# A change to a kernel

A Trainium2 kernel in raw Bass. Each change is traced through the code before it is run; then its result is given, and at the end why.

## The inputs

From the reference program:

~~~python
kernel_name = 'mk_sandwich_d1_jaxref_r4_ad9cb4'
~~~

The reference program's inputs, by name, type and shape:

~~~text
L0_attn_x: float32 [8, 1024, 256]
L0_attn_W_DQ: float32 [256, 64]
L0_attn_W_UQ: float32 [64, 256]
L0_attn_W_QR: float32 [64, 128]
L0_attn_W_DKV: float32 [256, 64]
L0_attn_W_UK: float32 [64, 256]
L0_attn_W_UV: float32 [64, 256]
L0_attn_W_KR: float32 [256, 8]
L0_attn_W_O: float32 [256, 256]
L0_ffn_integration_weight: float32 [256]
L0_ffn_mu: float32 [256]
L0_ffn_router_w1: float32 [256, 64]
L0_ffn_router_b1: float32 [64]
L0_ffn_router_w2: float32 [64, 8]
L0_ffn_router_b2: float32 [8]
L0_ffn_halt_w1: float32 [256, 64]
L0_ffn_halt_b1: float32 [64]
L0_ffn_halt_w2: float32 [64, 1]
L0_ffn_halt_b2: float32 [1]
L0_ffn_expert_w1: float32 [8, 512, 64]
L0_ffn_expert_b1: float32 [8, 64]
L0_ffn_expert_w2: float32 [8, 64, 768]
L0_ffn_expert_b2: float32 [8, 768]
L0_ffn_shared_w1: float32 [512, 64]
L0_ffn_shared_b1: float32 [64]
L0_ffn_shared_w2: float32 [64, 768]
L0_ffn_shared_b2: float32 [768]
L0_ffn_shared_weight: float32 []
L0_ffn_refine_w1: float32 [256, 512]
L0_ffn_refine_b1: float32 [512]
L0_ffn_refine_w2: float32 [512, 256]
L0_ffn_refine_b2: float32 [256]
~~~

## The kernel

This version passes the check below. Parts that the changes do not touch are left out, as marked.

~~~python
from contextlib import ExitStack
import numpy as np
import concourse.bass as bass
from concourse import mybir
F32 = mybir.dt.float32
F32R = mybir.dt.float32r
F16 = mybir.dt.float16
BF16 = mybir.dt.bfloat16
F8 = mybir.dt.float8e4
ALU = mybir.AluOpType
ACT = mybir.ActivationFunctionType
P = 128
BATCH, SEQ, D = 8, 1024, 256
TOKENS = BATCH * SEQ
TILES = SEQ // P
HEADS, HEAD, ROPE_DIM = 16, 16, 8
# ... lines 17 to 20 left out
QK_UP = 16.0
PV_LAG = 3
PROB_SETS = 4
BLOCK = 512
BT = BLOCK // P
# ... lines 26 to 32 stand in the diff
    qk_scale = 1.0 / np.sqrt(float(dh + dr))
    exp_hi = float(np.exp(CLIP * qk_scale))
    exp_lo = float(np.exp(-CLIP * qk_scale))
    exp_scale = float(qk_scale / QK_UP ** 2)
    BLOCKS = 3
    K_ORDER, Q_ORDER = (0, 0, 1), (0, 1, 0)
    STACK_DMAS = 4 * BLOCKS
    SCRATCH_DMAS = 6
# ... lines 41 to 56 left out
        for t, (kind, half, i) in PROJECTION.items():
            job_at[(b - 1) * STEPS + t] = (kind, b, half, i)
        for t, (kind, half, i) in OUTPUT.items():
            job_at[(b + 1) * STEPS + t] = (kind, b, half, i)
    jobs = [job_at[t] for t in sorted(job_at)]
    number = {job: n for n, job in enumerate(jobs)}
    ON_ACT = ("XT", "LAT", "KH", "QH", "V", "OT", "OR")
    ON_DVE = ("XT", "LAT", "KR", "QR", "KH", "QH", "OT")
    act_value = {job: n + 1 for n, job in enumerate([job for job in jobs if job[0] in ON_ACT])}
    dve_value = {job: n + 1 for n, job in enumerate([job for job in jobs if job[0] in ON_DVE])}
    TICKS = range(-2 * STEPS, ALL_STEPS + STEPS)
    with ExitStack() as ctx:
        def sb(name, shape, dt=F32):
            return ctx.enter_context(nc.sbuf_tensor(name, shape, dt))
        def sem(name):
# ... lines 72 to 96 stand in the diff
        v = sb("v", [P, 2, TILES, heads, dh + 1])
        probs = sb("probs", [P, PROB_SETS, 4, 512])
        acc_sb = sb("acc_sb", [P, 2, 512])
# ... lines 100 to 106 stand in the diff
        moments = sb("moments", [P, 3, TILES])
        x_mean = sb("x_mean", [P, TILES])
# ... lines 109 to 116 left out
        k_rope_dram = nc.dram_tensor("k_rope_scratch", (2, 2, dr, SEQ), F16, kind="Internal").ap()
        raw = probs[:].rearrange("p s u n -> p (s u n)")
# ... lines 119 to 126 stand in the diff
        cleared = sem("cleared")
        weights_ready = sem("weights_ready")
# ... lines 129 to 133 left out
        job_done = sem("job_done")
        act_evac = sem("act_evac")
        dve_evac = sem("dve_evac")
# ... lines 137 to 140 left out
        scratch_written = sem("scratch_written")
# ... lines 142 to 150 left out
        y_rstd_ready = sem("y_rstd_ready")
# ... lines 152 to 160 stand in the diff
            sp.dma_start(x_in[:], x_v[0]).then_inc(x_loaded, 16)
# ... lines 162 to 169 stand in the diff
                sp.dma_start(dst, src).then_inc(weights_in, 16)
            sp.wait_ge(cleared, 1)
            sp.dma_start(raw_kr[:, :, 0:dr], w_dram["W_KR"].rearrange("(k p) n -> p k n", p=P)).then_inc(weights_in, 16)
# ... lines 173 to 209 left out
            for w in range(-1, BATCH + 1):
# ... lines 211 to 217 left out
                if after + 1 < BATCH:
                    sp.wait_ge(job_done, number[("XT", after, 1, 1)] + 1)
                    sp.dma_start(x_in[:], x_v[after + 1]).then_inc(x_loaded, 16)
                if 0 <= before:
                    store_rows(before, 1)
                if after < BATCH:
                    write_scratch(after, 1)
# ... lines 225 to 231 stand in the diff
            pool.memset(tri[:], exp_hi)
            pool.memset(half_neg[:], -0.5).then_inc(cleared, 1)
            pool.wait_ge(cleared, 1)
            pool.memset(v[:, :, :, :, dh:dh + 1], 1.0)
            pool.affine_select(out=tri[:], in_=tri[:], compare_op=ALU.is_ge, fill=0.0, base=0,
                               pattern=[[0, 4], [1, P]], channel_multiplier=-1).then_inc(cleared, 1)
# ... lines 238 to 265 left out
            for w in range(-2, BATCH + 1):
# ... lines 267 to 277 left out
                    add_residual(before, 1)
# ... lines 279 to 284 stand in the diff
        def _(act):
            def read_out(job):
                kind, b, half, i = job
                src = psum[:, WORK_BANK + number[job] % 2, :]
                act.wait_ge(job_done, number[job] + 1)
                if kind == "XT":
                    if (b, half) != (0, 0):
                        pb, ph = (b, 0) if half else (b - 1, 1)
                        act.wait_ge(job_done, number[("LAT", pb, ph, 0)] + 1)
                    dst = xn_t[:, 0, i]
                if kind == "LAT":
# ... lines 296 to 302 stand in the diff
                    dst = kq_parts[:, 0 if kind == "KH" else 1, 0, i, :]
                if kind == "V":
# ... lines 305 to 346 left out
        def _(dve):
# ... lines 348 to 352 left out
            last.then_inc(weights_ready, 1)
            dve.wait_ge(weights_ready, 1)
# ... lines 355 to 362 stand in the diff
            last.then_inc(weights_ready, 1)
            dve.wait_ge(weights_ready, 2)
# ... lines 365 to 406 left out
            def read_out(job):
# ... lines 408 to 417 left out
                if kind == "QR":
# ... lines 419 to 422 left out
                    dve.tensor_tensor(dst[:], src, table[:, cols], ALU.mult).then_inc(dve_evac, 1)
                    return
# ... lines 425 to 431 stand in the diff
                if kind == "OT":
                    hi, lo = attn_t[:, 0, i].bitcast(F32), attn_t[:, 1, i]
                dve.wait_ge(act_evac, act_value[job])
                dve.tensor_tensor(lo, src, hi, ALU.subtract).then_inc(dve_evac, 1)
# ... lines 436 to 458 left out
            def y_normalize(b, half):
                dve.wait_ge(y_rstd_ready, 2 * b + half + 1)
                for t in range(4):
# ... lines 462 to 471 stand in the diff
                if tick - 2 in job_at and job_at[tick - 2][0] in ON_DVE:
# ... lines 473 to 489 left out
        def _(pe):
# ... lines 491 to 494 left out
            def product(out, w_hi, w_lo, x_hi, x_lo, start, stop):
                pe.matmul(out, w_hi, x_hi, start=start, stop=False)
                pe.matmul(out, w_lo, x_hi, start=False, stop=False)
                return pe.matmul(out, w_hi, x_lo, start=False, stop=stop)
# ... lines 499 to 505 left out
            def run(job):
# ... lines 507 to 513 left out
                if kind in ("KR", "LAT"):
                    w = w_kr if kind == "KR" else w_latent
                    out = bank[0:40] if kind == "KR" else bank
                    for k in range(2):
                        pe.wait_ge(dve_evac, dve_value[("XT", b, half, k)])
                        last = product(out, w[:, 0, k, :], w[:, 1, k, :], xn_t[:, 0, k], xn_t[:, 1, k], k == 0, k == 1)
# ... lines 520 to 535 stand in the diff
                        last = pe.transpose(bank[:, 128 * t:128 * t + 128], attn[:, 4 * half + t, 128 * i:128 * i + 128], ident[:])
# ... lines 537 to 576 left out
            for tick in TICKS:
# ... lines 578 to 583 left out
                for gci in range(ALL_ACCS):
                    if last_tick(gci) + PV_LAG + 1 == tick:
# ... lines 586 to 600 stand in the diff
    first_unit = {g: BT * i for i, g in enumerate(groups)}
# ... lines 602 to 619 left out
        kind, k = beside(gi)
# ... lines 621 to 634 left out
    number = {job: n for n, job in enumerate(jobs)}
    def on_act(job):
        return job[0] in ("XT", "RT", "H", "LG", "HT") or job[0] == "SP" and job[3] % 2 == 0
    def on_dve(job):
        return job[0] in ("XT", "MT") or job[0] == "SP" and job[3] % 2 == 1
    act_value = {job: n + 1 for n, job in enumerate([job for job in jobs if on_act(job)])}
    dve_value = {job: n + 1 for n, job in enumerate([job for job in jobs if on_dve(job)])}
# ... lines 642 to 645 left out
    for job in hidden:
# ... lines 647 to 650 left out
    with ExitStack() as ctx:
        def sb(name, shape, dt=F32):
            return ctx.enter_context(nc.sbuf_tensor(name, shape, dt))
        def sem(name):
            return ctx.enter_context(nc.semaphore(name))
# ... lines 656 to 679 stand in the diff
        vs = sb("vs", [P, 2, BT, D])
        masks = sb("masks", [P, MASKS, 2, 5, BLOCK], F8)
# ... lines 682 to 684 left out
        ctx_t = sb("ctx_t", [P, 2, 4, BLOCK], F32R)
# ... lines 686 to 692 stand in the diff
        alpha = sb("alpha", [P, 2, BT, SLOTS])
        coef = sb("coef", [P, 2, 2, BT, SLOTS])
# ... lines 695 to 702 left out
        level = sb("level", [P, BT, EXPERTS, EXPERTS])
        rank = sb("rank", [P, BT, EXPERTS])
# ... lines 705 to 711 stand in the diff
        x_loaded = [sem(f"f_x_loaded{q}") for q in range(XS)]
        mu_part = sem("f_mu_part")
        xf_stored = [sem(f"f_xf_stored{q}") for q in range(XS)]
        stats_ready = sem("f_stats_ready")
        rstd_ready = sem("f_rstd_ready")
        xn_ready = sem("f_xn_ready")
        job_done = sem("f_job_done")
# ... lines 719 to 736 left out
        def act_took(eng, job):
            eng.wait_ge(act_read, act_value[job])
        def dve_took(eng, job):
            eng.wait_ge(dve_read, dve_value[job])
        def bank_read(eng, job):
# ... lines 742 to 804 stand in the diff
                if k + XS < BLOCKS:
                    sp.wait_ge(xf_stored[k % XS], 16 * (k // XS + 1))
                    sp.dma_start(xs[:, k % XS], blk_v[k + XS]).then_inc(x_loaded[k % XS], 16)
            for q in range(XS):
# ... lines 809 to 819 stand in the diff
                pool.wait_ge(stats_ready, k + 1)
                pool.tensor_tensor(rstd[:, k], veps[:], half_neg[:], ALU.pow).then_inc(rstd_ready, 1)
            def lower_parts(job):
                _, k, it, m = job
# ... lines 824 to 844 left out
                    lower_parts(job)
# ... lines 846 to 852 stand in the diff
                kind, k, it, i = job
                src = bank(job)
                job_ready(act, job)
                if kind == "XT":
                    act.activation(ctx_t[:, 0, i], src, ACT.Copy, scale=-1.0 if i < 2 else 1.0).then_inc(act_read, 1)
# ... lines 858 to 890 left out
            def gate(n, s):
# ... lines 892 to 895 left out
                act.wait_ge(slot_done, SLOTS * n + s + 1)
                act.activation(gates[:, n % 2, s, first:2 * D], psum[:, AG_BANK + s, first:2 * D], ACT.Tanh,
# ... lines 898 to 903 stand in the diff
                if item[0] == "slot":
                    _, n, s = item
# ... lines 906 to 916 left out
                if item[0] == "MT":
                    k = item[1]
                    act.wait_ge(gap_ready, k + 1)
# ... lines 920 to 948 stand in the diff
            for q in range(2):
# ... lines 950 to 965 stand in the diff
                ins.then_inc(dve_step, 1)
                dve.wait_ge(dve_step, steps_made[0])
            def x_row_stats(k):
                dve.wait_ge(x_loaded[k % XS], 16 * (k // XS + 1))
# ... lines 970 to 1058 left out
            def integrate(n):
# ... lines 1060 to 1080 left out
                else:
# ... lines 1082 to 1085 left out
                    for s in range(SLOTS):
                        last = dve.scalar_tensor_tensor(out=z, in0=q[:, s], scalar=d[s], in1=z, op0=ALU.mult, op1=ALU.add)
                        if s < SLOTS - 1:
# ... lines 1089 to 1094 stand in the diff
            x_row_stats(1)
# ... lines 1096 to 1106 left out
            for n in range(UNITS):
# ... lines 1108 to 1140 left out
                if kind == "second":
                    if t == 1:
                        shared_lower(k, 1)
                    if t == 2:
# ... lines 1145 to 1155 stand in the diff
                if number[job] >= 3:
                    bank_read(pe, jobs[number[job] - 3])
# ... lines 1158 to 1242 left out
            for item in order:
                if item[0] == "slot":
# ... lines 1245 to 1251 stand in the diff
    BLOCKS = TOKENS // BLOCK
    mean, rstd = row_scale[:, 0], row_scale[:, 1]
    BUFS, AHEAD = 6, 4
# ... lines 1255 to 1262 left out
    number = {job: n for n, job in enumerate(order)}
    act_value = {job: n + 1 for n, job in enumerate([j for j in order if j[0] != "RF"])}
    dve_value = {job: n + 1 for n, job in enumerate([j for j in order if j[0] != "H"])}
    with ExitStack() as ctx:
        def sb(name, shape, dt=F32):
            return ctx.enter_context(nc.sbuf_tensor(name, shape, dt))
# ... lines 1269 to 1275 stand in the diff
        wf2 = sb("wf2", [P, 2, MC, D], F32R)
# ... lines 1277 to 1279 left out
        raw_f1 = sb("raw_f1", [P, 2, 2 * D])
        raw_f2 = sb("raw_f2", [P, MC, D])
        xf = sb("xf", [P, AHEAD, BT, D])
        x1 = sb("x1_r", [P, BUFS, BT, D])
# ... lines 1284 to 1286 left out
        gel = sb("gel_r", [P, 2, BLOCK])
# ... lines 1288 to 1294 left out
        cleared = sem("r_cleared")
        weights_in = sem("r_weights_in")
        split_step = sem("r_split_step")
        mu_part = sem("r_mu_part")
        weights_ready = sem("r_weights_ready")
# ... lines 1300 to 1302 left out
        job_done = sem("r_job_done")
# ... lines 1304 to 1314 left out
        def bank(job):
            return psum[:, number[job] % 8, :]
# ... lines 1317 to 1324 stand in the diff
        loads += [(mu_col[:, c:c + 1], W["mu"][P * c:P * c + P].unsqueeze(1)) for c in range(2)]
# ... lines 1326 to 1412 left out
            def after(ins):
                split[0] += 1
                ins.then_inc(split_step, 1)
                dve.wait_ge(split_step, split[0])
# ... lines 1417 to 1474 left out
        def _(pe):
# ... lines 1476 to 1481 left out
            for job in order:
# ... lines 1483 to 1502 left out
                if kind == "RF":
                    pe.wait_ge(lower_made, MC * (k + 1))
                    for n in range(2):
                        t = 2 * i + n
                        rows = slice(P * t, P * t + P)
                        for m in range(MC):
                            up, low = hid[:, k % 2, 0, m, rows], hid[:, k % 2, 1, m, rows]
                            pe.matmul(out[:, D * n:D * n + D], up, wf2[:, 0, m], start=(m == 0), stop=False)
# ... lines 1511 to 1520 stand in the diff
    cos = np.repeat(np.cos(ang), 2, axis=0)
    sin = np.repeat(np.sin(ang), 2, axis=0)
# ... lines 1523 to 1525 left out
def kernel(**inputs):
# ... lines 1527 to 1533 left out
    cos, sin = rope_tables()
    spread = np.zeros((2, EXPERTS, 5, P), np.float32)
# ... lines 1536 to 1542 left out
    consts = {"ident": given("ident", np.eye(P, dtype=np.float32)), "cos": given("cos", cos), "sin": given("sin", sin),
              "spread": given("spread", spread), "lower_no": given("lower_no", np.tril(np.ones((EXPERTS, EXPERTS), np.float32), -1))}
    x = given("x", np.asarray(inputs["L0_attn_x"]).reshape(TOKENS, D))
    attn_w, ffn_w = {}, {}
    for name, a in inputs.items():
# ... lines 1548 to 1551 left out
        elif name != "L0_attn_x":
            attn_w[name[len("L0_attn_"):]] = given(name, a)
# ... lines 1554 to 1560 stand in the diff
~~~

## The check

Each version is built for the chip and then run in the instruction-level simulator with its race detector on. The run must end, and the outputs must be finite and agree with the reference within bounds. A version can fail by a data race, a semaphore race, a deadlock, NaN or inf, wrong values, a read of memory that it has not written, or a refusal by the build. The simulator fills memory that was never written with NaN and refuses most reads of bytes that still belong to an earlier tile.

## Change 1, to the kernel above

~~~diff
--- before.py
+++ after.py
@@ -26,7 +26,87 @@
 EXPERTS, HIDDEN = 8, 64
 MC = EXPERTS * HIDDEN // P
 HALF_STEP = 0.05
-def attention(nc, x_dram, consts_dram, w_dram, x1_dram):
+G3 = 3 * D
+S_ROWS = 97
+FULL = 3
+EDGE, SHARED = 3, 4
+def place(nc, start, tensors):
+    out = []
+    for name, shape, dt in tensors:
+        out.append(nc.alloc_sbuf_tensor_at(name, [P, *shape], dt, offset=start))
+        start += int(np.prod(shape)) * (2 if dt == F16 else 4)
+    return out, start
+class Late:
+    WIDTH = 14592
+    def __init__(self, nc, ctx):
+        def sb(name, shape, dt=F32):
+            return ctx.enter_context(nc.sbuf_tensor(name, shape, dt))
+        self.start = -(-nc.sbuf_base // 32) * 32
+        sb("late", [P, self.WIDTH + 8])
+        shapes = (("w1", (2, 4, 5 * P)), ("w2", (2, FULL, G3)), ("w2y", (2, G3)), ("w2z", (2, G3)), ("ws2", (2, G3)), ("wr1", (2, 2, HIDDEN)))
+        parts, end = place(nc, self.start, [(name, shape, F32R) for name, shape in shapes])
+        self.w1, self.w2, self.w2y, self.w2z, self.ws2, self.wr1 = parts
+        parts, _ = place(nc, self.start, [("raw_" + name, shape, F32) for name, shape in shapes])
+        self.raw_w1, self.raw_w2, self.raw_w2y, self.raw_w2z, self.raw_ws2, self.raw_wr1 = parts
+        assert end == self.start + 4 * self.WIDTH
+        self.ident = sb("ident", [P, P])
+        self.b1 = sb("b1", [P, 5])
+        self.halt_w2 = sb("halt_w2", [P, 1])
+        self.halt_b2 = sb("halt_b2", [P, 1])
+        self.br1 = sb("br1", [HIDDEN, 1])
+        self.wr2 = sb("wr2", [HIDDEN, EXPERTS])
+        self.br2 = sb("br2", [P, EXPERTS])
+        self.mu = sb("mu_all", [P, D])
+        self.mu_col = sb("mu_col", [P, 2])
+        self.share = sb("share", [P, 4])
+        self.spread_w = sb("spread_w", [P, 5, P], BF16)
+        self.lower_no = sb("lower_no", [P, EXPERTS, EXPERTS])
+        self.x1_stored = ctx.enter_context(nc.semaphore("x1_stored"))
+        self.split = ctx.enter_context(nc.semaphore("late_split"))
+    SPLITS = 10
+    def loads(self, W, consts, tmp):
+        out = []
+        for c in range(4):
+            rows, dst = slice(P * c, P * c + P), self.raw_w1[:, 1, c]
+            out.append((dst[:, 0:384].rearrange("p (e h) -> p e h", e=6), W["expert_w1"][1:7, rows, :].rearrange("e p h -> p e h")))
+            out.append((dst[:, 384:448], W["expert_w1"][0, rows, :]))
+            out.append((dst[:, 448:512], W["expert_w1"][7, rows, :]))
+            out.append((dst[:, 512:576], W["shared_w1"][rows]))
+            if c < 2:
+                out.append((dst[:, 576:640], W["halt_w1"][rows]))
+        for m in range(FULL):
+            out.append((self.raw_w2[:, 1, m], W["expert_w2"][2 * m + 1:2 * m + 3].rearrange("f h n -> (f h) n")))
+            out.append((self.b1[:, m:m + 1], W["expert_b1"][2 * m + 1:2 * m + 3].rearrange("f h -> (f h)").unsqueeze(1)))
+        for i, e in ((0, 0), (1, 7)):
+            out.append((self.b1[64 * i:64 * i + 64, EDGE:EDGE + 1], W["expert_b1"][e].unsqueeze(1)))
+            for r in (0, 64):
+                out.append((self.raw_w2y[r:r + 64, i], W["expert_w2"][e]))
+            out.append((self.raw_w2z[64 * i:64 * i + 64, i], W["expert_w2"][e]))
+            for r in ((64, 96), (0, 32))[i]:
+                out.append((self.raw_w2z[r:r + EXPERTS, i], W["expert_b2"]))
+            out.append((tmp[64 * i:64 * i + EXPERTS, 0:5 * P].rearrange("p (i n) -> p i n", i=5), consts["spread"][i]))
+        out += [
+            (self.b1[0:64, SHARED:SHARED + 1], W["shared_b1"].unsqueeze(1)),
+            (self.b1[64:128, SHARED:SHARED + 1], W["halt_b1"].unsqueeze(1)),
+            (self.raw_ws2[0:64, 0], W["shared_w2"]),
+            (self.raw_ws2[64:128, 0], W["shared_w2"]),
+            (self.raw_ws2[0:64, 1], W["shared_w2"]),
+            (self.raw_ws2[64:65, 1], W["shared_b2"].unsqueeze(0)),
+            (self.raw_ws2[96:97, 1], W["shared_b2"].unsqueeze(0)),
+            (self.halt_w2[64:128], W["halt_w2"]),
+            (self.halt_b2[:], W["halt_b2"].partition_broadcast(P)),
+            (self.raw_wr1[:, 1], W["router_w1"].rearrange("(k p) h -> p k h", p=P)),
+            (self.br1[:], W["router_b1"].unsqueeze(1)),
+            (self.wr2[:], W["router_w2"]),
+            (self.br2[:], W["router_b2"].partition_broadcast(P)),
+            (self.mu[:], W["mu"].partition_broadcast(P)),
+            (self.mu_col[:, 0:1], W["mu"][0:P].unsqueeze(1)),
+            (self.mu_col[:, 1:2], W["mu"][P:2 * P].unsqueeze(1)),
+            (self.share[:, 0:1], W["shared_weight"].partition_broadcast(P)),
+            (self.lower_no[:], consts["lower_no"].partition_broadcast(P)),
+        ]
+        return out
+def attention(nc, late, x_dram, consts_dram, w_dram, late_dram, x1_dram):
     dh, dr, heads = HEAD, ROPE_DIM, HEADS
     x_v = x_dram.rearrange("(b t p) d -> b p t d", p=P, t=TILES)
     x1_v = x1_dram.rearrange("(b t p) d -> b p t d", p=P, t=TILES)
@@ -72,25 +152,21 @@
             return ctx.enter_context(nc.semaphore(name))
         psum = ctx.enter_context(nc.psum_tensor("psum_a", [P, 8, 512], F32))
         ACC_BANK, WORK_BANK = 4, 6
-        ident = sb("ident_a", [P, P])
-        w_latent = sb("w_latent", [P, 2, 2, 128], F32R)
-        w_kr = sb("w_kr", [P, 2, 2, 40], F32R)
-        w_qr = sb("w_qr", [64, 2, 2, heads * dr], F32R)
-        w_q = sb("w_q", [64, 2, D], F32R)
-        w_kv = sb("w_kv", [P, 2, 2, D], F32R)
+        ident = late.ident
+        y = sb("y", [P, 4, D])
+        early, end = place(nc, late.start, (
+            ("x_in", (TILES, D), F32), ("xn_t", (2, 2, 512), F32R), ("latent_t", (2, 512), F32R), ("rope_a", (512,), F32),
+            ("rope_b", (512,), F32), ("kq_parts", (2, 2, 2, 512), F16), ("q_rope_parts", (2, 512), F16), ("cos", (SEQ,), F32),
+            ("sin", (SEQ,), F32), ("w_latent", (2, 2, 128), F32R), ("w_kr", (2, 2, 40), F32R), ("w_qr", (2, 2, heads * dr), F32R),
+            ("w_q", (2, D), F32R), ("w_kv", (2, 2, D), F32R)))
+        assert end <= late.start + 4 * late.WIDTH
+        x_in, xn_t, latent_t, rope_a, rope_b, kq_parts, q_rope_parts, cos, sin, w_latent, w_kr, w_qr, w_q, w_kv = early
+        late_raw = sb("late_raw", [P, 5 * P])
+        late_up = sb("late_up", [P, G3], F32R)
         w_o = sb("w_o", [P, 2, 2, D], F32R)
-        cos = sb("cos", [P, SEQ])
-        sin = sb("sin", [P, SEQ])
         tri = sb("tri", [P, 4, P])
-        x_in = sb("x_in", [P, TILES, D])
-        xn_t = sb("xn_t", [P, 2, 2, 512], F32R)
-        latent_t = sb("latent_t", [P, 2, 512], F32R)
-        rope_a = sb("rope_a", [P, 512])
-        rope_b = sb("rope_b", [P, 512])
         k_rope_a = sb("k_rope_a", [dr, 512])
         k_rope_b = sb("k_rope_b", [dr, 512])
-        kq_parts = sb("kq_parts", [P, 2, 2, 2, 512], F16)
-        q_rope_parts = sb("q_rope_parts", [P, 2, 512], F16)
         k_rope_parts = sb("k_rope_parts", [dr, 2, 512], F16)
         k_stack = sb("k_stack", [BLOCKS * (dh + dr), heads, SEQ], F16)
         q_stack = sb("q_stack", [BLOCKS * (dh + dr), heads, SEQ], F16)
@@ -100,7 +176,6 @@
         recip = sb("recip", [P, 2, 4, 4])
         attn = sb("attn", [P, TILES, D])
         attn_t = sb("attn_t", [P, 2, 2, 512], F32R)
-        y = sb("y", [P, 4, D])
         x_res = sb("x_res", [P, 4, D])
         x_stats = sb("x_stats", [P, TILES, 6])
         y_stats = sb("y_stats", [P, 4, 6])
@@ -119,8 +194,8 @@
         raw_kv = raw[:, 0:512].rearrange("p (f n) -> p f n", f=2)
         raw_kr = raw[:, 512:592].rearrange("p (k n) -> p k n", k=2)
         raw_latent = raw[:, 768:1024].rearrange("p (k n) -> p k n", k=2)
-        raw_qr = raw[0:64, 1024:1280].rearrange("p (f h r) -> p f h r", f=2, r=dr)
-        raw_q = raw[0:64, 1280:1536]
+        raw_qr = raw[:, 1024:1280].rearrange("p (f h r) -> p f h r", f=2, r=dr)
+        raw_q = raw[:, 1280:1536]
         raw_o = raw[:, 1536:2048].rearrange("p (k n) -> p k n", k=2)
         weights_in = sem("weights_in")
         ident_in = sem("ident_in")
@@ -152,9 +227,12 @@
         y_ready = sem("y_ready")
         sum_ready = sem("sum_ready")
         x_res_loaded = sem("x_res_loaded")
-        x1_stored = sem("x1_stored")
+        x1_stored = late.x1_stored
+        late_cleared = sem("late_cleared")
+        late_in = sem("late_in")
+        late_loads = late.loads(late_dram, consts_dram, late_raw)
         block = ctx.enter_context(nc.Block())
-        N_WEIGHTS = 10
+        N_WEIGHTS = 14
         POOL_STEPS_HALF = 5
         @block.sync
         def _(sp):
@@ -162,8 +240,10 @@
             sp.dma_start(ident[:], consts_dram["ident"]).then_inc(ident_in, 16)
             for dst, src in ((raw_latent[:, :, 0:64], w_dram["W_DQ"].rearrange("(k p) n -> p k n", p=P)),
                              (raw_latent[:, :, 64:128], w_dram["W_DKV"].rearrange("(k p) n -> p k n", p=P)),
-                             (raw_qr[:, 0], w_dram["W_QR"].rearrange("p (h r) -> p h r", r=dr)),
-                             (raw_q, w_dram["W_UQ"]),
+                             (raw_qr[0:64, 0], w_dram["W_QR"].rearrange("p (h r) -> p h r", r=dr)),
+                             (raw_qr[64:128, 0], w_dram["W_QR"].rearrange("p (h r) -> p h r", r=dr)),
+                             (raw_q[0:64], w_dram["W_UQ"]), (raw_q[64:128], w_dram["W_UQ"]),
+                             (raw_kv[0:64, 0], w_dram["W_UK"]), (raw_kv[0:64, 1], w_dram["W_UV"]),
                              (raw_kv[64:128, 0], w_dram["W_UK"]), (raw_kv[64:128, 1], w_dram["W_UV"]),
                              (raw_o, w_dram["W_O"].rearrange("(k p) n -> p k n", p=P)),
                              (cos[:], consts_dram["cos"]), (sin[:], consts_dram["sin"])):
@@ -225,7 +305,10 @@
                     sp.wait_ge(scratch_written, 16 * SCRATCH_DMAS * 2 * (after + 1))
                     for g in range(GROUPS):
                         load_stacks(after, g)
-            sp.wait_ge(x1_stored, 16 * 2 * BATCH)
+                if after == BATCH - 1:
+                    sp.wait_ge(late_cleared, 1)
+                    for dst, src in late_loads:
+                        sp.dma_start(dst, src).then_inc(late_in, 16)
         @block.gpsimd
         def _(pool):
             pool.memset(raw_kr, 0.0)
@@ -279,6 +362,15 @@
                 if 0 <= after < BATCH:
                     k_rope(after, 1)
                     q_rope(after, 1)
+                if after == BATCH - 1:
+                    pool.wait_ge(job_done, number[("V", after, 1, 1)] + 1)
+                    pool.wait_ge(act_evac, act_value[("V", after, 1, 1)])
+                    pool.wait_ge(dve_evac, dve_value[("QH", after, 1, 1)])
+                    pool.wait_ge(scratch_written, 16 * SCRATCH_DMAS * 2 * BATCH)
+                    for c in (2, 3):
+                        pool.memset(late.raw_w1[:, 1, c, 576:640], 0.0)
+                    pool.memset(late.raw_w2z[:], 0.0)
+                    pool.memset(late.raw_ws2[:, 1], 0.0).then_inc(late_cleared, 1)
                 if 0 <= after + 1 < BATCH:
                     x_scale(after + 1)
         @block.scalar
@@ -296,7 +388,8 @@
                     if (b, half) != (0, 0):
                         pb, ph = (b, 0) if half else (b - 1, 1)
                         act.wait_ge(job_done, number[("V", pb, ph, 1)] + 1)
-                    dst = latent_t[:, 0]
+                    act.activation(latent_t[0:64, 0], src[0:64], ACT.Copy)
+                    dst, src = latent_t[64:128, 1], src[64:128]
                 if kind in ("KH", "QH"):
                     if (b, half) != (0, 0):
                         act.wait_ge(scratch_written, 16 * SCRATCH_DMAS * (2 * b + half))
@@ -355,8 +448,8 @@
             shares = ((w_latent[:, 0], w_latent[:, 1], raw_latent, 1.0), (w_kr[:, 0], w_kr[:, 1], raw_kr, 1.0),
                       (w_qr[:, 0], w_qr[:, 1], raw_qr.rearrange("p f h r -> p f (h r)"), 1.0),
                       (w_q[:, 0], w_q[:, 1], raw_q, QK_UP),
-                      (w_kv[64:128, 0, 0], w_kv[64:128, 1, 0], raw_kv[64:128, 0], QK_UP),
-                      (w_kv[64:128, 0, 1], w_kv[64:128, 1, 1], raw_kv[64:128, 1], 1.0),
+                      (w_kv[:, 0, 0], w_kv[:, 1, 0], raw_kv[:, 0], QK_UP),
+                      (w_kv[:, 0, 1], w_kv[:, 1, 1], raw_kv[:, 1], 1.0),
                       (w_o[:, 0], w_o[:, 1], raw_o, 1.0))
             for hi, _, src, scale in shares:
                 last = dve.tensor_scalar(hi, src, scale, None, ALU.mult)
@@ -425,7 +518,10 @@
                 if kind == "XT":
                     hi, lo = xn_t[:, 0, i].bitcast(F32), xn_t[:, 1, i]
                 if kind == "LAT":
-                    hi, lo = latent_t[:, 0].bitcast(F32), latent_t[:, 1]
+                    dve.wait_ge(act_evac, act_value[job])
+                    dve.tensor_tensor(latent_t[64:128, 0], src[0:64], latent_t[0:64, 0].bitcast(F32), ALU.subtract)
+                    dve.tensor_tensor(latent_t[0:64, 1], src[64:128], latent_t[64:128, 1].bitcast(F32), ALU.subtract).then_inc(dve_evac, 1)
+                    return
                 if kind in ("KH", "QH"):
                     f = 0 if kind == "KH" else 1
                     hi, lo = kq_parts[:, f, 0, i, :], kq_parts[:, f, 1, i, :]
@@ -462,10 +558,53 @@
                     last = dve.tensor_scalar(y[:, t, :], y[:, t, :], y_mean[:, t:t + 1], y_rstd[:, t:t + 1],
                                              ALU.subtract, ALU.mult)
                 last.then_inc(y_ready, 1)
+            def split_late(step):
+                w1, w2, w2y, w2z, ws2, wr1 = late.w1, late.w2, late.w2y, late.w2z, late.ws2, late.wr1
+                raw_w1, raw_w2, raw_z, raw_s2, raw_r1 = late.raw_w1, late.raw_w2, late.raw_w2z, late.raw_ws2, late.raw_wr1
+                bias_rows = ((0, slice(96, 96 + EXPERTS)), (1, slice(32, 32 + EXPERTS)))
+                if step == 0:
+                    dve.wait_ge(late_in, 16 * len(late_loads))
+                    dve.tensor_scalar(late.halt_b2[:], late.halt_b2[:], 0.5, None, ALU.mult)
+                    for r in (0, 64):
+                        dve.tensor_copy(late.spread_w[r:r + EXPERTS], late_raw[r:r + EXPERTS].rearrange("p (i n) -> p i n", i=5))
+                    last = dve.tensor_copy(w2y[:], late.raw_w2y[:])
+                else:
+                    dve.wait_ge(late.split, step)
+                if step == 1:
+                    last = dve.tensor_copy(w1[:, 0], raw_w1[:, 1])
+                if step == 2:
+                    last = dve.tensor_copy(w2[:, 0], raw_w2[:, 1])
+                if step == 3:
+                    dve.tensor_copy(wr1[:, 0], raw_r1[:, 1])
+                    dve.tensor_copy(ws2[:, 0], raw_s2[:, 0])
+                    for i, rows in bias_rows:
+                        last = dve.tensor_copy(late_up[rows], raw_z[rows, i])
+                if step == 4:
+                    for i, rows in bias_rows:
+                        dve.tensor_tensor(raw_z[rows, i], raw_z[rows, i], late_up[rows].bitcast(F32), ALU.subtract)
+                    for i, rows in ((0, slice(0, 64)), (1, slice(64, 128))):
+                        last = dve.tensor_tensor(raw_z[rows, i], raw_z[rows, i], w2y[rows, i].bitcast(F32), ALU.subtract)
+                if step == 5:
+                    dve.tensor_copy(late_up[96:97], raw_s2[96:97, 1])
+                    last = dve.tensor_copy(w2z[:], raw_z[:])
+                if step == 6:
+                    dve.tensor_tensor(raw_s2[96:97, 1], raw_s2[96:97, 1], late_up[96:97].bitcast(F32), ALU.subtract)
+                    last = dve.tensor_tensor(raw_s2[0:64, 1], raw_s2[0:64, 1], ws2[0:64, 0].bitcast(F32), ALU.subtract)
+                if step == 7:
+                    last = dve.tensor_tensor(w1[:, 1, 0:2], raw_w1[:, 1, 0:2], w1[:, 0, 0:2].bitcast(F32), ALU.subtract)
+                if step == 8:
+                    dve.tensor_tensor(wr1[:, 1], raw_r1[:, 1], wr1[:, 0].bitcast(F32), ALU.subtract)
+                    last = dve.tensor_tensor(w1[:, 1, 2:4], raw_w1[:, 1, 2:4], w1[:, 0, 2:4].bitcast(F32), ALU.subtract)
+                if step == 9:
+                    dve.tensor_copy(ws2[0:S_ROWS, 1], raw_s2[0:S_ROWS, 1])
+                    last = dve.tensor_tensor(w2[:, 1], raw_w2[:, 1], w2[:, 0].bitcast(F32), ALU.subtract)
+                last.then_inc(late.split, 1)
             for tick in TICKS:
                 w, t = tick // STEPS, tick % STEPS
                 if 0 <= tick - 1 < ALL_STEPS:
                     clip(tick - 1)
+                if w == BATCH - 1 and 24 <= t < 24 + late.SPLITS:
+                    split_late(t - 24)
                 for gci in range(ALL_ACCS):
                     if last_tick(gci) + PV_LAG + 3 == tick:
                         divide(gci)
@@ -520,16 +659,19 @@
                 if kind in ("QR", "KH", "QH", "V"):
                     pe.wait_ge(dve_evac, dve_value[("LAT", b, half, 0)])
                 if kind == "QR":
-                    last = product(bank, w_qr[:, 0, i], w_qr[:, 1, i], latent_t[0:64, 0], latent_t[0:64, 1], True, True)
+                    pe.matmul(bank, w_qr[:, 0, i], latent_t[:, 0], start=True, stop=False)
+                    last = pe.matmul(bank, w_qr[:, 1, i], latent_t[:, 0], start=False, stop=True)
                 if kind in ("KH", "QH"):
-                    p0, w = (64, w_kv[64:128, :, 0]) if kind == "KH" else (0, w_q[:])
+                    x, w = (latent_t[:, 1], w_kv[:, :, 0]) if kind == "KH" else (latent_t[:, 0], w_q[:])
                     m = slice(128 * i, 128 * i + 128)
-                    last = product(bank, w[:, 0, m], w[:, 1, m], latent_t[p0:p0 + 64, 0], latent_t[p0:p0 + 64, 1], True, True)
+                    pe.matmul(bank, w[:, 0, m], x, start=True, stop=False)
+                    last = pe.matmul(bank, w[:, 1, m], x, start=False, stop=True)
                 if kind == "V":
                     for n in range(2):
                         rows = slice(128 * (2 * i + n), 128 * (2 * i + n) + 128)
-                        last = product(bank[:, 256 * n:256 * n + 256], latent_t[64:128, 0, rows], latent_t[64:128, 1, rows],
-                                       w_kv[64:128, 0, 1], w_kv[64:128, 1, 1], True, True)
+                        out = bank[:, 256 * n:256 * n + 256]
+                        pe.matmul(out, latent_t[:, 1, rows], w_kv[:, 0, 1], start=True, stop=False)
+                        last = pe.matmul(out, latent_t[:, 1, rows], w_kv[:, 1, 1], start=False, stop=True)
                 if kind == "OT":
                     pe.wait_ge(attn_ready, ACCS * b + CHUNKS * (GROUPS - 1) + half + 1)
                     for t in range(4):
@@ -586,15 +728,11 @@
                         turn(gci)
                 if tick in job_at:
                     run(job_at[tick])
-def mixture(nc, x1_dram, consts_dram, w_dram, xf_dram, row_scale):
+def mixture(nc, late, x1_dram, xf_dram, row_scale):
     blk_v = x1_dram.rearrange("(i t p) d -> i p t d", p=P, t=BT)
     xf_v = xf_dram.rearrange("(i t p) d -> i p t d", p=P, t=BT)
     BLOCKS = TOKENS // BLOCK
-    G3 = 3 * D
     SLOTS = 3
-    S_ROWS = 97
-    FULL = 3
-    EDGE, SHARED = 3, 4
     XS, MASKS = 4, 3
     mean, rstd = row_scale[:, 0], row_scale[:, 1]
     groups = [(0, 0)] + [g for k in range(BLOCKS - 1) for g in ((k + 1, 0), (k, 1))] + [(BLOCKS - 1, 1)]
@@ -656,24 +794,11 @@
         psum = ctx.enter_context(nc.psum_tensor("psum_f", [P, 8, 512], F32))
         B_BANK, AG_BANK = 3, 5
         soft_psum = psum[:, B_BANK:B_BANK + 2, :].rearrange("p a n -> p (a n)")
-        ident = sb("ident_f", [P, P])
-        w1 = sb("w1", [P, 2, 4, 5 * P], F32R)
-        b1 = sb("b1", [P, 5])
-        w2 = sb("w2", [P, 2, FULL, G3], F32R)
-        w2y = sb("w2y", [P, 2, G3], F32R)
-        w2z = sb("w2z", [P, 2, G3], F32R)
-        ws2 = sb("ws2", [P, 2, G3], F32R)
-        halt_w2 = sb("halt_w2", [P, 1])
-        halt_b2 = sb("halt_b2", [P, 1])
-        wr1 = sb("wr1", [P, 2, 2, HIDDEN], F32R)
-        br1 = sb("br1", [HIDDEN, 1])
-        wr2 = sb("wr2", [HIDDEN, EXPERTS])
-        br2 = sb("br2", [P, EXPERTS])
-        mu = sb("mu_all", [P, D])
-        mu_col = sb("mu_col", [P, 2])
-        share = sb("share", [P, 4])
-        spread_w = sb("spread_w", [P, 5, P], BF16)
-        lower_no = sb("lower_no", [P, EXPERTS, EXPERTS])
+        ident, w1, w2, w2y, w2z, ws2, wr1 = late.ident, late.w1, late.w2, late.w2y, late.w2z, late.ws2, late.wr1
+        b1, br1, wr2, br2 = late.b1, late.br1, late.wr2, late.br2
+        halt_w2, halt_b2, mu, mu_col, share = late.halt_w2, late.halt_b2, late.mu, late.mu_col, late.share
+        spread_w, lower_no = late.spread_w, late.lower_no
+        soft_b = sb("soft_b", [P, 2, SLOTS, D])
         half_neg = sb("half_neg_f", [P, BT])
         one_gelu = sb("one_gelu", [P, 2])
         xs = sb("xs", [P, XS, BT, D])
@@ -686,7 +811,6 @@
         gel = sb("gel", [P, GELS + 1, BLOCK])
         picked = sb("picked", [P, 2, 2, 2, 4, P], F32R)
         gates = sb("gates", [P, 2, SLOTS, 2 * D])
-        soft_b = sb("soft_b", [P, 2, SLOTS, D])
         terms = sb("terms", [P, SLOTS, 2, D])
         router_h = sb("router_h", [HIDDEN, BLOCK])
         onehot = sb("onehot", [P, BT, P])
@@ -705,7 +829,6 @@
         chosen = sb("chosen", [P, BT, EXPERTS])
         earlier = sb("earlier", [P, BT, EXPERTS])
         cleared = sem("f_cleared")
-        weights_in = sem("f_weights_in")
         split_step = sem("f_split_step")
         weights_ready = sem("f_weights_ready")
         share_tanh = sem("f_share_tanh")
@@ -742,63 +865,13 @@
             (dve_took if on_dve(job) else act_took)(eng, job)
         def tile_of(t):
             return slice(P * t, P * t + P)
-        raw = masks[:].rearrange("p a s m n -> p (a s m n)").bitcast(F32)
-        raw_vs = vs[:].rearrange("p a t n -> p (a t n)")
-        raw_w1 = [raw[:, 640 * c:640 * c + 640] for c in range(4)]
-        raw_w2 = [raw_vs[:, 0:G3], raw_vs[:, G3:2 * G3], raw[:, 2560:2560 + G3]]
-        raw_r1 = raw[:, 3584:3712].rearrange("p (k n) -> p k n", k=2)
-        raw_ez = gates[:].rearrange("p a s n -> p (a s n)").rearrange("p (f i n) -> p f i n", f=2, i=2)
-        raw_e, raw_z = raw_ez[:, 0], raw_ez[:, 1]
-        raw_s2 = soft_b[0:S_ROWS, 0].rearrange("p s n -> p (s n)")
-        raw_s2u = soft_b[:, 1].rearrange("p s n -> p (s n)")
-        raw_spread = gel[:].rearrange("p g n -> p (g n)")[:, 0:5 * P].rearrange("p (i n) -> p i n", i=5)
-        W = w_dram
-        loads = [(ident[:], consts_dram["ident"]), (lower_no[:], consts_dram["lower_no"].partition_broadcast(P))]
-        for c in range(4):
-            rows = slice(P * c, P * c + P)
-            loads.append((raw_w1[c][:, 0:384].rearrange("p (e h) -> p e h", e=6),
-                          W["expert_w1"][1:7, rows, :].rearrange("e p h -> p e h")))
-            loads.append((raw_w1[c][:, 384:448], W["expert_w1"][0, rows, :]))
-            loads.append((raw_w1[c][:, 448:512], W["expert_w1"][7, rows, :]))
-            loads.append((raw_w1[c][:, 512:576], W["shared_w1"][rows]))
-            if c < 2:
-                loads.append((raw_w1[c][:, 576:640], W["halt_w1"][rows]))
-        for m in range(FULL):
-            loads.append((raw_w2[m], W["expert_w2"][2 * m + 1:2 * m + 3].rearrange("f h n -> (f h) n")))
-            loads.append((b1[:, m:m + 1], W["expert_b1"][2 * m + 1:2 * m + 3].rearrange("f h -> (f h)").unsqueeze(1)))
-        for i, e in ((0, 0), (1, 7)):
-            loads.append((b1[64 * i:64 * i + 64, EDGE:EDGE + 1], W["expert_b1"][e].unsqueeze(1)))
-            for r in (0, 64):
-                loads.append((raw_e[r:r + 64, i], W["expert_w2"][e]))
-            for r in ((64, 96), (0, 32))[i]:
-                loads.append((raw_z[r:r + EXPERTS, i], W["expert_b2"]))
-            loads.append((raw_spread[64 * i:64 * i + EXPERTS], consts_dram["spread"][i]))
-        loads += [
-            (b1[0:64, SHARED:SHARED + 1], W["shared_b1"].unsqueeze(1)),
-            (b1[64:128, SHARED:SHARED + 1], W["halt_b1"].unsqueeze(1)),
-            (raw_s2[0:64], W["shared_w2"]),
-            (raw_s2u[64:128], W["shared_w2"]),
-            (raw_s2[64:65], W["shared_b2"].unsqueeze(0)),
-            (raw_s2[96:97], W["shared_b2"].unsqueeze(0)),
-            (halt_w2[64:128], W["halt_w2"]),
-            (halt_b2[:], W["halt_b2"].partition_broadcast(P)),
-            (raw_r1, W["router_w1"].rearrange("(k p) h -> p k h", p=P)),
-            (br1[:], W["router_b1"].unsqueeze(1)),
-            (wr2[:], W["router_w2"]),
-            (br2[:], W["router_b2"].partition_broadcast(P)),
-            (mu[:], W["mu"].partition_broadcast(P)),
-            (mu_col[:, 0:1], W["mu"][0:P].unsqueeze(1)),
-            (mu_col[:, 1:2], W["mu"][P:2 * P].unsqueeze(1)),
-            (share[:, 0:1], W["shared_weight"].partition_broadcast(P)),
-        ]
         block = ctx.enter_context(nc.Block())
         @block.sync
         def _(sp):
+            sp.wait_ge(late.x1_stored, 16 * XS)
             for k in range(XS):
                 sp.dma_start(xs[:, k], blk_v[k]).then_inc(x_loaded[k], 16)
-            sp.wait_ge(cleared, 1)
-            for dst, src in loads:
-                sp.dma_start(dst, src).then_inc(weights_in, 16)
+            sp.wait_ge(late.x1_stored, 16 * BLOCKS)
             for k in range(BLOCKS):
                 sp.wait_ge(unit_done, first_unit[k, 1] + BT)
                 sp.dma_start(xf_v[k], xs[:, k % XS]).then_inc(xf_stored[k % XS], 16)
@@ -809,11 +882,6 @@
                 sp.wait_ge(xf_stored[q], 16 * len(range(q, BLOCKS, XS)))
         @block.gpsimd
         def _(pool):
-            for c in (2, 3):
-                pool.memset(raw_w1[c][:, 576:640], 0.0)
-            pool.memset(raw_z, 0.0)
-            pool.memset(soft_b[:, 0], 0.0)
-            pool.memset(raw_spread, 0.0)
             pool.memset(one_gelu[:], 0.0)
             pool.memset(half_neg[:], -0.5).then_inc(cleared, 1)
             def x_scale(k):
@@ -846,7 +914,7 @@
         @block.scalar
         def _(act):
             act.wait_ge(cleared, 1)
-            act.wait_ge(weights_in, 16 * len(loads))
+            act.wait_ge(late.split, late.SPLITS)
             act.activation(share[:, 1:2], share[:, 0:1], ACT.Tanh, scale=0.5).then_inc(share_tanh, 1)
             act.wait_ge(weights_ready, 1)
             def read_out(job):
@@ -898,6 +966,8 @@
                                scale=0.5).then_inc(gate_read, 1)
             def softplus(n, slots):
                 act.wait_ge(slot_done, SLOTS * n + slots.stop)
+                if n == 0:
+                    act.wait_ge(late.x1_stored, 16 * BLOCKS)
                 src = soft_psum[:, slots.start * D:slots.stop * D]
                 act.activation(soft_b[:, n % 2, slots], src.rearrange("p (s n) -> p s n", n=D), ACT.Softplus).then_inc(b_read, 1)
             for item in order:
@@ -920,29 +990,12 @@
                     act.activation(gap[:, 1], gap[:, 0], ACT.Tanh, scale=0.5).then_inc(gap_tanh, 1)
         @block.vector
         def _(dve):
-            dve.wait_ge(weights_in, 16 * len(loads))
+            dve.wait_ge(late.split, late.SPLITS)
             split = [0]
             def after(ins):
                 split[0] += 1
                 ins.then_inc(split_step, 1)
                 dve.wait_ge(split_step, split[0])
-            dve.tensor_scalar(halt_b2[:], halt_b2[:], 0.5, None, ALU.mult)
-            dve.tensor_copy(spread_w[:], raw_spread)
-            shares = [(w1[:, :, c], raw_w1[c]) for c in range(4)]
-            shares += [(w2[:, :, m], raw_w2[m]) for m in range(FULL)]
-            shares += [(ws2[0:S_ROWS], raw_s2), (wr1, raw_r1)]
-            for parts, src in shares:
-                dve.tensor_copy(parts[:, 0], src)
-            dve.tensor_copy(w2z[:], raw_z)
-            after(dve.tensor_copy(w2y[:], raw_e))
-            for parts, src in shares:
-                dve.tensor_tensor(parts[:, 1], src, parts[:, 0].bitcast(F32), ALU.subtract)
-            for i, rows, r in ((0, slice(0, 64), 96), (1, slice(64, 128), 32)):
-                dve.tensor_tensor(w2z[rows, i], raw_e[rows, i], w2y[rows, i].bitcast(F32), ALU.subtract)
-                last = dve.tensor_tensor(w2z[r:r + EXPERTS, i], raw_z[r:r + EXPERTS, i], w2z[r:r + EXPERTS, i].bitcast(F32), ALU.subtract)
-            after(last)
-            after(dve.tensor_copy(ws2[64:65, 1], ws2[64:65, 0].bitcast(F32)))
-            after(dve.tensor_copy(ws2[64:128, 0], raw_s2u[64:128]))
             dve.memset(onehot[:], 0.0)
             after(dve.memset(terms[:], 0.0))
             zeros = terms[:].rearrange("p s a n -> p (s a n)")[:, 0:BLOCK]
@@ -950,16 +1003,17 @@
                 dve.tensor_scalar(shid[64:128, q, 1], zeros[64:128], 1.0, None, ALU.add)
                 dve.tensor_scalar(hid[64:128, q, 0, 0], zeros[64:128], 1.0, None, ALU.add)
                 dve.tensor_scalar(hid[0:64, q, 0, 4], zeros[0:64], 1.0, None, ALU.add)
-            dve.wait_ge(share_tanh, 1)
-            dve.tensor_scalar(share[:, 2:3], share[:, 1:2], -0.25, 0.25, ALU.mult, ALU.add)
-            dve.tensor_scalar(share[:, 3:4], share[:, 1:2], 0.25, -0.25, ALU.mult, ALU.add)
-            for q in range(2):
-                last = dve.tensor_scalar(alpha[:, q, :, 0], share[:, 1:2].to_broadcast([P, BT]), 0.5, 0.5, ALU.mult, ALU.add)
-            after(last)
-            dve.wait_ge(mu_part, 1)
-            dve.tensor_tensor(b1[:], b1[:], psum[:, 0, 0:5], ALU.add)
-            after(dve.tensor_tensor(br1[:], br1[:], psum[0:HIDDEN, 0, 5:6], ALU.add))
-            dve.sem_inc(weights_ready, 2)
+            def first_values():
+                dve.wait_ge(share_tanh, 1)
+                dve.tensor_scalar(share[:, 2:3], share[:, 1:2], -0.25, 0.25, ALU.mult, ALU.add)
+                dve.tensor_scalar(share[:, 3:4], share[:, 1:2], 0.25, -0.25, ALU.mult, ALU.add)
+                for q in range(2):
+                    last = dve.tensor_scalar(alpha[:, q, :, 0], share[:, 1:2].to_broadcast([P, BT]), 0.5, 0.5, ALU.mult, ALU.add)
+                after(last)
+                dve.wait_ge(mu_part, 1)
+                dve.tensor_tensor(b1[:], b1[:], psum[:, 0, 0:5], ALU.add)
+                after(dve.tensor_tensor(br1[:], br1[:], psum[0:HIDDEN, 0, 5:6], ALU.add))
+                dve.sem_inc(weights_ready, 2)
             steps_made = [0]
             def then_wait(ins):
                 steps_made[0] += 1
@@ -1089,6 +1143,7 @@
                             then_wait(last)
                     last.then_inc(unit_done, 1)
             x_row_stats(0)
+            first_values()
             x_normalize(0)
             for c in range(2):
                 x_lower(0, 0, c)
@@ -1145,11 +1200,13 @@
                         coefficients(k, 1)
         @block.tensor
         def _(pe):
-            pe.wait_ge(weights_in, 16 * len(loads))
+            pe.wait_ge(late.split, late.SPLITS)
             for m in range(6):
                 for c in range(2):
-                    w = raw_w1[c][:, P * m:P * m + P] if m < 5 else raw_r1[:, c]
-                    last = pe.matmul(psum[0:w.shape[1], 0, m:m + 1], w, mu_col[:, c:c + 1], start=(c == 0), stop=(c == 1))
+                    for part in range(2):
+                        w = w1[:, part, c, P * m:P * m + P] if m < 5 else wr1[:, part, c]
+                        last = pe.matmul(psum[0:w.shape[1], 0, m:m + 1], w.bitcast(F32), mu_col[:, c:c + 1],
+                                         start=(c == 0 and part == 0), stop=(c == 1 and part == 1))
             last.then_inc(mu_part, 1)
             pe.wait_ge(weights_ready, 1)
             def bank_free(job):
@@ -1245,7 +1302,7 @@
                     second_layer(*item[1:])
                 else:
                     run(item)
-def refine(nc, x1_dram, consts_dram, w_dram, xf_dram, row_scale, out_dram):
+def refine(nc, late, x1_dram, consts_dram, w_dram, xf_dram, row_scale, out_dram):
     x1_v = x1_dram.rearrange("(i t p) d -> i p t d", p=P, t=BT)
     xf_v = xf_dram.rearrange("(i t p) d -> i p t d", p=P, t=BT)
     out_v = out_dram.rearrange("(i t p) d -> i p t d", p=P, t=BT)
@@ -1269,7 +1326,7 @@
         def sem(name):
             return ctx.enter_context(nc.semaphore(name))
         psum = ctx.enter_context(nc.psum_tensor("psum_r", [P, 8, 512], F32))
-        ident = sb("ident_r", [P, P])
+        ident = late.ident
         mu_col = sb("mu_col_r", [P, 2])
         wf1 = sb("wf1", [P, 2, 2, 2 * D], F32R)
         bf1 = sb("bf1", [P, MC])
@@ -1317,8 +1374,7 @@
         def job_ready(eng, job):
             eng.wait_ge(job_done, number[job] + 1)
         W = w_dram
-        loads = [(ident[:], consts_dram["ident"]),
-                 (raw_f1[:], W["refine_w1"].rearrange("(k p) n -> p k n", p=P)),
+        loads = [(raw_f1[:], W["refine_w1"].rearrange("(k p) n -> p k n", p=P)),
                  (raw_f2[:], W["refine_w2"].rearrange("(m p) n -> p m n", p=P)),
                  (bf2[:], W["refine_b2"].partition_broadcast(P)),
                  (iw[:], W["integration_weight"].partition_broadcast(P))]
@@ -1511,10 +1567,10 @@
                             pe.matmul(out[:, D * n:D * n + D], up, wf2[:, 1, m], start=False, stop=False)
                             last = pe.matmul(out[:, D * n:D * n + D], low, wf2[:, 0, m], start=False, stop=(m == MC - 1))
                 last.then_inc(job_done, 1)
-def feed_forward(nc, x1_dram, consts_dram, w_dram, xf_dram, out_dram):
+def feed_forward(nc, late, x1_dram, consts_dram, w_dram, xf_dram, out_dram):
     with nc.sbuf_tensor("row_scale", [P, 2, TOKENS // BLOCK, BT], F32) as row_scale:
-        mixture(nc, x1_dram, consts_dram, w_dram, xf_dram, row_scale[:])
-        refine(nc, x1_dram, consts_dram, w_dram, xf_dram, row_scale[:], out_dram)
+        mixture(nc, late, x1_dram, xf_dram, row_scale[:])
+        refine(nc, late, x1_dram, consts_dram, w_dram, xf_dram, row_scale[:], out_dram)
 def rope_tables():
     inv = np.float32(10000.0) ** (-np.arange(0, ROPE_DIM, 2, dtype=np.float32) / np.float32(ROPE_DIM))
     ang = np.arange(SEQ, dtype=np.float32)[None, :] * inv[:, None]
@@ -1554,7 +1610,9 @@
     x1 = nc.dram_tensor("x1_scratch", (TOKENS, D), F32, kind="Internal").ap()
     xf = nc.dram_tensor("xf_scratch", (TOKENS, D), F32, kind="Internal").ap()
     out = nc.dram_tensor("out", (TOKENS, D), F32, kind="ExternalOutput").ap()
-    attention(nc, x, consts, attn_w, x1)
-    feed_forward(nc, x1, consts, ffn_w, xf, out)
+    with ExitStack() as ctx:
+        late = Late(nc, ctx)
+        attention(nc, late, x, consts, attn_w, ffn_w, x1)
+        feed_forward(nc, late, x1, consts, ffn_w, xf, out)
     r = run(nc, [arrays], core_ids=[0])
     return r.results[0]["out"].reshape(BATCH, SEQ, D)
~~~

### Trace

1. Hunks in order.
- `Late`: a 14600-word `late` buffer with F32R and F32 views at one address, small weights, semaphores `x1_stored` and `late_split`.
- Attention: the early tensors are placed inside `late`; `y` becomes its first own SBUF tensor; `late_raw` and `late_up` are new; `w_q`, `w_qr`, `w_kv` fill 128 rows.
- SP: 14 weight loads, late loads after `late_cleared`, final `x1_stored` wait removed.
- Pool: late memsets. ACT and DVE: LAT split over two row halves. DVE: ten `split_late` steps. PE: two matmuls for QR, KH, QH, V.
- Mixture: loads and splitting removed, waits on `late.split` and `late.x1_stored`, `soft_b` moved first, `first_values` moved. Refine: shared `ident`.

2. Do the early tensors fit? 8192+8192+4096+2048+2048+8192+2048+4096+4096+2048+640+2048+2048+4096 = 53888 bytes, under 4·14592 = 58368. The late shapes are 5120+4608+1536·3+256 = 14592 words, so the `end` assertion holds.

3. Is there room overall? `late` and its small tensors take about 61.7 KB; attention's printed own tensors take 162432 bytes plus small ones, together about 224.7 KB. Physical SBUF is 229376 bytes; the Trainium skill's SBUF page gives about 208 KiB usable after descriptor scratch, which this would exceed. The old mixture is itself large: weights 58368, masks 15360, `ctx_t` 16384, `xs` 16384, `picked` 16384, `gates` 12288, `vs` 8192, `soft_b` and `terms` 12288, and `hid` with five 2 KiB chunks, two slots and apparently two parts, 40960. With `shid`, `gel` and the smaller tensors that passes 208 KiB as well. The shapes of `hid` and `shid` are left out, so a refusal is possible but not shown.

4. Weight loads: `raw_latent` 2, `raw_qr` 2, `raw_q` 2, `raw_kv` 4, `raw_o` 1, cos and sin 2, `raw_kr` 1: 14 = `N_WEIGHTS`.

5. LAT data. ACT writes hi to `latent_t[0:64, 0]` and `latent_t[64:128, 1]`. DVE writes q-lo to `latent_t[64:128, 0]` and kv-lo to `latent_t[0:64, 1]`, each with one PSUM input and inputs starting in one quadrant. The weights are duplicated over both halves, so w_hi and w_lo each multiply hi+lo. DVE waits on `act_evac`, and PE waits on `dve_evac`, so both parts are covered. Values hold.

6. Can a late memset or DMA hit a live early tensor? Pool waits for `job_done` and `act_evac` of V(7,1,1), `dve_evac` of QH(7,1,1), and scratch count 16·6·16 = 1536. These cover PE readers, evacuations and the DMAs reading `kq_parts` and `q_rope_parts`; pool's own rope reads feed the counted DMAs. SP issues those writes before waiting on `late_cleared`, so there is no wait cycle. The memsets of `raw_w2z` and `raw_ws2` precede the DMAs through `late_cleared`.

7. Splitting by hand. Step 0 waits for all late loads and rounds `w2y`, loaded for both row halves and both i. Step n waits for split ≥ n. Step 3 saves rounded bias rows 96:104 and 32:40 in `late_up`; step 4 subtracts them and subtracts `w2y`; step 5 copies `w2z` and puts row 96 in `late_up`, after step 4's read completed. Step 6 leaves low parts in rows 0:64 and 96 of `ws2` part 1; row 64 stays high. Steps 7, 8 and 9 finish `w1`, `wr1`, `ws2` and `w2`. The tenth increment meets `SPLITS` = 10. These layouts match the removed code.

8. `spread_w` gets only rows 0:8 and 64:72, where the old code filled every row. Its reader is left out; no fault is shown.

9. PE's mu products now add hi and lo parts as F32, four matmuls per column with start only on the first. Each column finishes before the next start clears bits, so sums stand. `first_values` still precedes the normalisation and the raised `weights_ready`.

10. What replaces the removed end wait on x1 stores? Two half stores per batch give 16 stores and a final count of 256. Mixture's SP waits only for 64 before loading blocks 0 to 3; the full 256 gates its later loop and ACT's first `softplus`. The last store may thus be in flight as mixture begins. The DMA page of the Trainium skill says data is known to have landed only at the full completion count.

11. What memory does that store read? The source line is left out, but `y_normalize` fills `y`, `add_residual` follows, and the change relocates `y` and guards `soft_b` with the store count; `y` is the evident source. `y` starts at attention's SBUF base right after `late` and takes bytes 0 to 4095.

12. Does `soft_b` alone cover those bytes? `feed_forward` first allocates `row_scale`, `[P, 2, 16, 4]` F32, 512 bytes, at the base `y` had. Hence `row_scale` is relative bytes 0 to 511, which is `y[:, 0, 0:128]`, and `soft_b` spans 512 to 6655. The softplus gate protects only the latter.

13. Who writes `row_scale`, and when? `mean, rstd = row_scale[:, 0], row_scale[:, 1]`. For k = 0, `x_row_stats(0)` waits `x_loaded[0]` ≥ 16, then pool waits `stats_ready` and executes `pool.tensor_tensor(rstd[:, k], ...)`. The chain reaches back to `x1_stored` ≥ 64, four stores of sixteen. `first_values` and `late.split` ≥ 10 add nothing about store 16. SP's wait for 256 comes after it issues the four loads and does not hold DVE or pool. Even with every engine past attention's block end, store issue is not store completion.

14. Middle and last trips: reuse of `y` makes earlier stores finish in turn, so the 64 gate is sound for x1 blocks 0 to 3, and later rows are gated by 256. Only the last read of `y` against the first writes of `mean` and `rstd` is unordered.

15. Ranking: the `row_scale` write over `y` has no ordering edge on any schedule, so a race detector should report it. Space refusal and the unseen `spread_w` reader are weaker. The forecast is a data race at the start of mixture.

Verdict before the run: it fails with a data race (chance of passing: 27 in 100).

### Result

The version failed with a data race.

~~~text
RaceCondition: Single-core race (core 0)
READ(half_neg_f) without proper synchronization with prior op WRITE(half_neg_f) which is Pool instruction #152, but this READ is only synchronized with Pool instructions through #150.
Prior Instruction I-12735 :  PL Memset out=[dt.float32@half_neg_f_set:[[4, 128], [1, 4]]] mode=Const constant=3204448256  update:S[f_cleared]++1
Current Instruction I-12737 :  PL TensorTensor wait:S[f_stats_ready]>=1 out=[dt.float32@row_scale_set+64:[[128, 128], [1, 4]]] in=[dt.float32@veps_f_set:[[4, 128], [1, 4]], dt.float32@half_neg_f_set:[[4, 128], [1, 4]]] op=AluOpType.pow  update:S[f_rstd_ready]++1
~~~

## Trying a fix

In `mixture`, Pool instruction #152, `pool.memset(half_neg[:], -0.5).then_inc(cleared, 1)`, writes what the `pow` in `x_scale` reads. That read waits only for `f_stats_ready` >= 1, which proves Pool work through #150. Before the change, SP waited for `cleared` before the weight loads and DVE waited for `weights_in`, so the statistics followed the memset. The change removed those loads; DVE now waits for `late.split`, made during attention, and for `x_loaded`. Pool must wait for its own memset. Placed right after it, one wait serves every `x_scale`. Step 12 names a second missing edge: `row_scale` takes the first 512 bytes of `y`. Allocating `late_raw` before `y` puts those bytes over data finished before `late.split` reaches ten, and leaves `y` wholly under the guarded `soft_b`.

~~~diff
--- before.py
+++ after.py
@@ -154,4 +154,5 @@
         ACC_BANK, WORK_BANK = 4, 6
         ident = late.ident
+        late_raw = sb("late_raw", [P, 5 * P])
         y = sb("y", [P, 4, D])
         early, end = place(nc, late.start, (
@@ -162,5 +163,4 @@
         assert end <= late.start + 4 * late.WIDTH
         x_in, xn_t, latent_t, rope_a, rope_b, kq_parts, q_rope_parts, cos, sin, w_latent, w_kr, w_qr, w_q, w_kv = early
-        late_raw = sb("late_raw", [P, 5 * P])
         late_up = sb("late_up", [P, G3], F32R)
         w_o = sb("w_o", [P, 2, 2, D], F32R)
@@ -885,4 +885,5 @@
             pool.memset(one_gelu[:], 0.0)
             pool.memset(half_neg[:], -0.5).then_inc(cleared, 1)
+            pool.wait_ge(cleared, 1)
             def x_scale(k):
                 pool.wait_ge(stats_ready, k + 1)
~~~

The memset is the only increment of `cleared` in `mixture`, so waiting for 1 ends and orders every later Pool read. The allocation swap costs no bytes: `late_raw` takes relative bytes 0 to 2559 and `y` 2560 to 6655, the end of `soft_b`. DVE reads `late_raw` before mixture begins, and ACT has both guards. The remaining risk is another edge lost with `weights_in`, or an unguarded overlap in left-out lines. A pass is likelier than not. Chance of passing: 79 in 100.

The patched version passed the check.

The pass confirms that Pool's added wait supplies the missing edge; nothing was run on a chip. The allocation swap adds no wait, and no run tested it alone. "Step 12 names a second missing edge" claims too much: step 12 names an overlap, steps 13 and 14 claim that nothing orders it, and the hindsight below gives an order that likely holds. That `y` feeds the last store, and that the memset is "the only increment" of `cleared`, are guesses at left-out lines.

## Why change 1 failed

Program order on Pool does not count as completion; the message sets this rule. Before the change a second path also protected the read: ACT waited for `cleared` before `share_tanh`, and DVE awaited that before `x_row_stats(0)`.

Likely only the checker objects. Both instructions start at partition 0, so each Q7 core reads what it wrote, and the Trainium skill's GPSIMD page warns of partitions that a different core wrote. The added wait then likely only quiets the check.

The trace in hindsight. The data race was forecast by a wrong cause. Step 15 decided it.

Step 15 claims "no ordering edge on any schedule, so a race detector should report it". The detector reported a different edge. The claim, made in step 14 too, is likely false. SP issues the last store before the load that `x_loaded[0]` counts, and within one ring a later packet's write comes after an earlier packet's read. If both DMAs use the same rings, `x_loaded[0]` >= 16 therefore puts the store's reads of `y` before the statistics. The result does not prove the `y` and `row_scale` pair safe, and the patched version moves `y`, so its pass does not judge that claim either. The store's source in step 11 and the reuse order in step 14 rest on left-out lines.

Step 9 notes that `first_values` precedes the normalisation but not that it now follows `x_row_stats(0)`. Step 13 reaches the faulty `pool.tensor_tensor` without asking who orders its `half_neg` input.

The result settles step 3's space doubt, since the program was built. The passing run settles step 8's doubt about `spread_w` as far as the check goes.

To carry over. When a change removes or moves startup waits, list every buffer whose semaphore reached its reader only through those waits, same-engine Pool write and read pairs included, and retrace each path to the first read.
